# A change to a kernel

A Trainium2 kernel in Tile for eight cores. Each change is traced through the code before it is run; then its result is given, and at the end why.

## The inputs

From the reference program:

~~~python
kernel_name = 'mk_vit_tower_cls_d1_tok_img1024_r4_862aa5'
~~~

The reference program's inputs, by name, type and shape, before any split over the cores:

~~~text
x: bfloat16 [64, 3, 224, 224]
cls_tok: bfloat16 [1, 1, 256]
L0_tok_W_embed: bfloat16 [768, 256]
L0_tok_b_embed: bfloat16 [256]
L0_tok_pos_embed: bfloat16 [1, 196, 256]
L0_attn_W_qkv: bfloat16 [768, 256]
L0_attn_b_qkv: bfloat16 [768]
L0_attn_W_proj: bfloat16 [256, 256]
L0_attn_b_proj: bfloat16 [256]
L0_attn_proj_mat: bfloat16 [64, 16]
L0_ffn_gate_w: bfloat16 [256, 32]
L0_ffn_gate_b: bfloat16 [32]
L0_ffn_w1: bfloat16 [32, 256, 1024]
L0_ffn_b1: bfloat16 [32, 1024]
L0_ffn_w2: bfloat16 [32, 1024, 256]
L0_ffn_b2: bfloat16 [32, 256]
~~~

## The kernel

This version passes the check below. Parts that the changes do not touch are left out, as marked.

~~~python
from contextlib import ExitStack
import numpy as np
import ml_dtypes
import concourse.bass as bass
import concourse.tile as tile
from concourse import mybir
from concourse.replica_groups import get_cc_xor_peer_info
BF = mybir.dt.bfloat16
F32 = mybir.dt.float32
F16 = mybir.dt.float16
U32 = mybir.dt.uint32
ALU = mybir.AluOpType
ACT = mybir.ActivationFunctionType
AX = mybir.AxisListType
NT = 13
TOK = 1576
RPC = 128 * NT
CAP = 946
BIG = 100000.0
IMG = 197
ALL8 = ("core_a", "core_b", "hbm")
def input_shard_spec():
    return {
        "x": (ALL8, None, None, None),
        "L0_ffn_w1": (ALL8, None, None),
        "L0_ffn_b1": (ALL8, None),
        "L0_ffn_w2": (ALL8, None, None),
        "L0_ffn_b2": (ALL8, None),
    }
def _pairs():
    res = []
    for i in range(NT):
        n = min(128, TOK - i * 128)
        for b in range(8):
            lo = max(0, b * IMG - i * 128)
            hi = min(n, (b + 1) * IMG - i * 128)
            if hi > lo:
                res.append((i, b, lo, hi))
    return res
def _pack(nc, pool, name, parts, dt, eng):
    arr = np.ascontiguousarray(np.concatenate([p.reshape(128, -1) for p in parts.values()], axis=1))
    d = nc.inline_tensor(arr, name=name + "_c")
    t = pool.tile(list(arr.shape), dt, name=name)
    eng.dma_start(out=t[:], in_=d[:])
    res, o = {}, 0
    for k, p in parts.items():
        w = p.reshape(128, -1).shape[1]
        ap = t[:, o : o + w]
        if p.ndim == 3:
            ap = ap.rearrange("p (a b) -> p a b", b=p.shape[2])
        res[k] = ap
        o += w
    return res
class _Order:
    def __init__(self, banks):
        self.free = {}
        self.busy = {}
        self.banks = {k: [(0.0, b) for b in v] for k, v in banks.items()}
        self.jobs = []
        self.end = 0.0
        self.seq = 0
    def spawn(self, gen, prio, ready=None):
        job = [self.end + 0.2 if ready is None else ready, prio, self.seq, gen, None]
        self.seq += 1
        job[4] = next(gen)
        self.jobs.append(job)
    def alloc(self, kind):
        lst = self.banks[kind]
        k = min(range(len(lst)), key=lambda z: lst[z][0])
        return lst.pop(k)[1]
    def release(self, kind, bank):
        self.banks[kind].append((self.end + 0.15, bank))
    def run(self):
        while self.jobs:
            best = None
            for job in self.jobs:
                eng, cost, kind, cond = job[4]
                if cond is not None and not cond():
                    continue
                start = max(self.free.get(eng, 0.0), job[0])
                if kind is not None:
                    if not self.banks[kind]:
                        continue
                    start = max(start, min(t for t, _ in self.banks[kind]))
                key = (round(start / 0.15), job[1], job[2])
                if best is None or key < best[0]:
                    best = (key, start, job)
            _, start, job = best
            eng, cost = job[4][0], job[4][1]
            self.end = start + cost
            self.free[eng] = self.end
            self.busy[eng] = self.busy.get(eng, 0.0) + cost
            end = self.end
            try:
                job[4] = next(job[3])
                job[0] = end + (0.13 if job[4][0] == eng else 0.2)
            except StopIteration:
                self.jobs.remove(job)
def kernel(tc, ins, outs):
# ... lines 100 to 102 left out
    pairs = _pairs()
    pid_v = nc.vector.partition_id()
    xg = nc.dram_tensor("xg", [8, RPC, 256], BF)
    rret = nc.dram_tensor("rret", [4, 8, 1024, 256], BF)
    addd = nc.dram_tensor("addd", [2, IMG, 256], BF)
    ident_n = np.eye(128, dtype=np.float32)
    em = np.zeros((128, 4, 256), np.float32)
    for r in range(2):
        for kq in range(2):
            for hf in range(2):
                for h4 in range(4):
                    for hl in range(2):
                        em[64 * r + kq * 16 + hf * 8 + h4 * 2 + hl, kq * 2 + hf, h4 * 64 : h4 * 64 + 64] = -1.0
    pm4m = np.zeros((128, 8, 64), np.float32)
    for p in range(128):
        pm4m[p, 4 * (p // 64) + (p // 16) % 4] = 0.5
    vm = np.zeros((128, len(pairs)), np.float32)
    for k, (i, b, lo, hi) in enumerate(pairs):
        vm[lo:hi, k] = 1.0
    tokid_n = np.zeros((128, NT), np.float32)
    tval_n = np.zeros((128, NT), np.float32)
    for i in range(NT):
        for p in range(128):
            tokid_n[p, i] = p * NT + i + 1
            tval_n[p, i] = 1.0 if i * 128 + p < TOK else 0.0
    def row(v):
        return np.tile(np.asarray(v, np.float32), (128, 1))
    with (
        tc.sbuf_pool(name="const", bufs=1) as cp,
        tc.sbuf_pool(name="work", bufs=2) as wp,
        tc.sbuf_pool(name="big", bufs=1) as bigp,
    ):
        es = ExitStack()
        es2 = ExitStack()
        ep = es.enter_context(tc.sbuf_pool(name="early", bufs=1))
        psb = es.enter_context(tc.psum_pool(name="psb", bufs=1))
        banks = [psb.tile([128, 512], F32, name=f"bank{j}") for j in range(8)]
        order = _Order({"m": banks[0:7]})
        kvb = banks[7][:, 0:272].rearrange("p (a b) -> p a b", b=34)
        xs = bigp.tile([97, TOK, 16], BF, name="xs", offset=0)
        we = ep.tile([97, 8, 256], BF, name="we")
        addt = ep.tile([128, NT, 256], BF, name="addt")
        xsi = xs[:, :, :].rearrange("p (b t) x -> p b (t x)", b=8)
        wev = ins["L0_tok_W_embed"].rearrange("(q s m) e -> s q m e", s=2, m=8)
        def load_image(b, parts=(0, 1), engs=None):
            for s in parts:
                for c in range(3):
                    p0 = s * 48 + c * 16
                    src = ins["x"][b, c].rearrange("(h y) w -> y h w", y=16)[:, :, 8 * s : 224]
                    dst = xsi[p0 : p0 + 16, b, 16:].rearrange("p (h w) -> p h w", w=224)[:, :, 0 : 224 - 8 * s]
                    (engs or nc.sync).dma_start(out=dst, in_=src)
        af = addd[:, :, :].rearrange("b t e -> (b t) e")
        def load_add(i):
            n = min(128, TOK - i * 128)
            o = (i * 128) % IMG
            nc.sync.dma_start(out=addt[:n, i, :], in_=af[o : o + n])
# ... lines 159 to 163 left out
        cb = _pack(nc, cp, "cbf", {"ident": ident_n.astype(bf), "esel": em.astype(bf),
                                   "tri": np.triu(np.ones((128, 128)), 1).astype(bf)}, BF, nc.gpsimd)
        nc.scalar.dma_start(out=we[96:97, 0, :], in_=ins["L0_tok_b_embed"].rearrange("(o e) -> o e", o=1))
        load_image(0, (1,), nc.scalar)
        wqn = ep.tile([128, 6, 256], BF, name="wqn")
        nc.gpsimd.dma_start(out=wqn[:], in_=ins["L0_attn_W_qkv"].rearrange("(o p) d -> p o d", p=128))
        nc.scalar.dma_start(out=addt[0:1, 0, :], in_=cls_e)
        nc.scalar.dma_start(out=addt[1:128, 0, :], in_=pos_e[0, 0:127])
        nc.vector.memset(xs[96:97, :, 0], 1.0)
        nc.vector.memset(xsi[:, :, 0:16], 0.0)
        pmn = cp.tile([64, 16], BF, name="pmn")
        nc.gpsimd.dma_start(out=pmn[:], in_=ins["L0_attn_proj_mat"][:, :])
        bn = cp.tile([38, 128], BF, name="bn")
        nc.gpsimd.dma_start(out=bn[0:32], in_=ins["L0_ffn_b1"].rearrange("e (f p) -> (e f) p", p=128))
        nc.gpsimd.dma_start(out=bn[32:38], in_=ins["L0_attn_b_qkv"].rearrange("(o p) -> o p", p=128))
        cf = _pack(nc, cp, "cff", {
            "pm4": pm4m, "half": np.stack([np.arange(128) < 64, np.arange(128) >= 64], axis=1).astype(np.float32),
            "vmask": vm, "iota32": row(np.arange(32)), "tokid": tokid_n, "srcoff": row(np.arange(8) * RPC),
            "below": row([1.0 if c < me else 0.0 for me in range(8) for c in range(8)])}, F32, nc.gpsimd)
        bvb = cp.tile([128, 256], BF, name="bvb")
        nc.gpsimd.dma_start(out=bvb[:], in_=ins["L0_attn_b_qkv"][512:768].rearrange("(o e) -> o e", o=1).broadcast_to([128, 256]))
        nc.gpsimd.dma_start(out=addd[:, 0, :], in_=cls_e.broadcast_to([2, 256]))
        nc.gpsimd.dma_start(out=addd[:, 1:IMG, :], in_=pos_e.broadcast_to([2, 196, 256]))
        bpb = cp.tile([128, 256], BF, name="bpb")
        nc.gpsimd.dma_start(out=bpb[:], in_=ins["L0_attn_b_proj"].rearrange("(o e) -> o e", o=1).broadcast_to([128, 256]))
        wpn = ep.tile([128, 2, 256], BF, name="wpn")
        nc.gpsimd.dma_start(out=wpn[:], in_=ins["L0_attn_W_proj"].rearrange("(o p) d -> p o d", p=128))
        gbb = cp.tile([128, 32], BF, name="gbb")
        nc.gpsimd.dma_start(out=gbb[:], in_=ins["L0_ffn_gate_b"].rearrange("(o e) -> o e", o=1).broadcast_to([128, 32]))
        gw = cp.tile([128, 2, 32], BF, name="gw")
        nc.gpsimd.dma_start(out=gw[:], in_=ins["L0_ffn_gate_w"].rearrange("(k p) e -> p k e", p=128))
        ch = _pack(nc, cp, "cfh", {"iotal": row(np.arange(256)).astype(np.float16), "iotaa": row(np.arange(128)).astype(np.float16)}, F16, nc.gpsimd)
        iotal, iotaa = ch["iotal"], ch["iotaa"]
        ident, esel, tri = cb["ident"], cb["esel"], cb["tri"]
        pm4, half, vmask, iota32 = cf["pm4"], cf["half"], cf["vmask"], cf["iota32"]
        tokid, srcoff, below = cf["tokid"], cf["srcoff"], cf["below"]
        nxt = 1
        for b in range(1, 8):
            load_image(b)
            while nxt < NT and nxt * 128 < (b + 1) * IMG:
                load_add(nxt)
                nxt += 1
        onesm = cp.tile([128, 128], BF, name="onesm")
        nc.vector.memset(onesm[:], 1.0)
        eps4 = cp.tile([128, 1], F32, name="eps4")
        nc.vector.memset(eps4[:], 1e-4)
        eps6 = cp.tile([128, 1], F32, name="eps6")
        nc.vector.memset(eps6[:], 1e-6)
        mhalf = cp.tile([128, 1], F32, name="mhalf")
        nc.vector.memset(mhalf[:], -0.5)
        one1 = cp.tile([128, 1], F32, name="one1")
        nc.vector.memset(one1[:], 1.0)
        warm = cp.tile([128, 1], F32, name="warm")
        nc.scalar.activation(warm[:], eps4[:], ACT.Exp)
        wqT = ep.tile([128, 2, 768], BF, name="wqT")
        wpT = cp.tile([128, 2, 256], BF, name="wpT")
        bT = cp.tile([128, 38], F32, name="bT")
        p4 = cp.tile([128, 2, 256], BF, name="p4")
        pmr = ep.tile([64, 8, 16], BF, name="pmr")
        esel2 = ep.tile([128, 2, 4, 256], BF, name="esel2")
        def weight_prep():
            for k in range(2):
                yield ("PE", 0.5, "m", None)
                bk = order.alloc("m")
                tp = bk[:, :].bitcast(BF)
                for o in range(6):
                    nc.tensor.transpose(tp[:, o * 128 : o * 128 + 128], wqn[:, o, k * 128 : k * 128 + 128], ident)
                yield ("ACT" if k else "DVE", 0.7, None, None)
                if k:
# ... lines 233 to 235 left out
                order.release("m", bk)
            flags["wq"] = True
            yield ("DVE", 0.1, None, None)
            nc.vector.tensor_copy(pmr[:], pmn[:].rearrange("p (o d) -> p o d", o=1).broadcast_to([64, 8, 16]))
            yield ("PE", 0.2, "m", None)
            bk = order.alloc("m")
            tp = bk[:, :].bitcast(BF)
            nc.tensor.transpose(tp[:, 0:64], pmr[:].rearrange("p a b -> p (a b)"), ident[0:64, 0:64])
            nc.tensor.transpose(tp[:, 64:102], bn[:], ident[0:38, 0:38])
            yield ("DVE", 0.1, None, None)
            nc.vector.tensor_copy(bT[:], tp[:, 64:102])
            flags["bT"] = True
            yield ("DVE", 1.4, None, None)
            nc.vector.tensor_tensor(
                p4[:].rearrange("p r (h f) -> p (r h) f", h=4),
                tp[:, 0:64].rearrange("p (o f) -> p o f", o=1).broadcast_to([128, 8, 64]),
                pm4, ALU.mult)
            order.release("m", bk)
            for r in range(2):
                nc.vector.tensor_scalar(esel2[:, r], esel, half[:, r : r + 1], None, ALU.mult)
            flags["p4"] = True
            yield ("PE", 0.3, "m", None)
            bk = order.alloc("m")
            tp = bk[:, :].bitcast(BF)
            for k in range(2):
                for o in range(2):
                    nc.tensor.transpose(tp[:, k * 256 + o * 128 : k * 256 + o * 128 + 128], wpn[:, o, k * 128 : k * 128 + 128], ident)
            yield ("DVE", 0.5, None, None)
            nc.vector.tensor_copy(wpT[:].rearrange("p k d -> p (k d)"), tp[:, 0:512])
            order.release("m", bk)
        h2 = cp.tile([128, NT, 256], F32, name="h2")
        h = h2
        qpT = ep.tile([128, 8, RPC], BF, name="qpT")
        attnT = ep.tile([128, 2, RPC], BF, name="attnT")
        xn2 = cp.tile([128, NT, 256], BF, name="xn2")
        mpk = [ep.tile([128, 128], BF, name=f"mpk{i}") for i in range(6)]
        for t in mpk:
            nc.gpsimd.memset(t[:], 0.0)
        kvs = [ep.tile([128, 8, 34], BF, name=f"kvs{i}") for i in range(2)]
        for t in kvs:
            nc.gpsimd.memset(t[:], 0.0)
        vaug = ep.tile([128, len(pairs), 16, 17], BF, name="vaug")
        nc.gpsimd.tensor_copy(vaug[:, :, :, 16], vmask.rearrange("p (k o) -> p k o", o=1).broadcast_to([128, len(pairs), 16]))
        nc.gpsimd.memset(xn2[:, 12, :], 0.0)
        oh = cp.tile([128, 2, NT, 32], BF, name="oh")
        ohs = cp.tile([128, NT, 32], BF, name="ohs")
        mxv = cp.tile([128, NT, 8], F32, name="mxv")
        mxi = cp.tile([128, NT, 8], U32, name="mxi")
        ei = cp.tile([128, NT, 2], F32, name="ei")
# ... lines 285 to 288 left out
        w1s = bigp.tile([128, 4, 2, 1024], BF, name="w1s", offset=0)
        w2s = bigp.tile([128, 4, 8, 256], BF, name="w2s", offset=16384)
        b2b = bigp.tile([128, 4, 256], BF, name="b2b", offset=32768)
        flags = {}
        state = {"done": 0, "ns": 0, "hold": 0}
        def bf_bank(bank):
            return bank[:, :].bitcast(BF)
        def token_gen(i):
            n = min(128, TOK - i * 128)
            t0 = i * 128
            yield ("PE", 0.97, "m", (lambda: i < 6 or flags.get(("tok", i - 6))))
            hp = order.alloc("m")
            for m in range(8):
                kk = 97 if m == 0 else 96
                nc.tensor.matmul(hp[:n, 0:256], lhsT=xs[:kk, t0 : t0 + n, m], rhs=we[:kk, m, :], start=(m == 0), stop=False)
            nc.tensor.matmul(hp[:n, 0:256], lhsT=ident[:n, :n], rhs=addt[:n, i, :], start=False, stop=True)
            yield ("ACT", 0.27, None, None)
            nc.scalar.copy(h[:n, i, :], hp[:n, 0:256])
            order.release("m", hp)
            st = wp.tile([128, 6], F32, name="bsta", bufs=6)
            mv = wp.tile([128, 2], F32, name="bmva", bufs=6)
            rs = wp.tile([128, 2], F32, name="brsa", bufs=6)
# ... lines 311 to 319 left out
            xn = wp.tile([128, 256], BF, name="xn", bufs=6)
# ... lines 321 to 328 left out
            xT = wp.tile([128, 2, 128], BF, name="xT", bufs=6)
# ... lines 330 to 339 left out
            qkT = wp.tile([128, 4, 128], BF, name="qkT", bufs=6)
# ... lines 341 to 344 left out
            mx = wp.tile([128, 2, 2, 8], F32, name="mx", bufs=6)
            mp = mpk[i % 6]
            F = {}
            cnt_ = {"red": 0}
            def reduce_gen(kq, r):
                f = F[kq, r]
                yield ("DVE", 0.6, None, None)
                nc.vector.tensor_reduce(mx[:n, r, kq, :], f[:n].rearrange("p (h f) -> p h f", f=64), AX.X, ALU.max)
                cnt_["red"] += 1
                if kq == 0:
                    order.release("m", f)
# ... lines 356 to 376 left out
            mT = wp.tile([128, 128], BF, name="mT", bufs=6)
# ... lines 378 to 380 left out
            kp = wp.tile([128, 8, 128], BF, name="kp", bufs=6)
            parts = {"n": 0}
            def kexp_gen(r, f):
                yield ("ACT", 0.57, None, None)
                nc.scalar.activation(kp[:n, r * 4 : r * 4 + 4, :].rearrange("p a b -> p (a b)"), f[:n], ACT.Exp, bias=eps4[:n])
                order.release("m", f)
                parts["n"] += 1
                if parts["n"] == 2:
                    state["hold"] -= 1
            def qexp_gen(r, f):
                yield ("ACT", 0.57, None, None)
                nc.scalar.activation(qpT[:, r * 4 : r * 4 + 4, t0 : t0 + n],
                                     f[:].rearrange("p (a t) -> p a t", t=128)[:, :, :n], ACT.Exp, bias=eps4[:])
                order.release("m", f)
                flags["q", i] = flags.get(("q", i), 0) + 1
# ... lines 396 to 435 left out
        def bias_gen(i, n):
            yield ("POOL", 0.62, None, None)
            nc.gpsimd.tensor_tensor(h[:n, i, :], h[:n, i, :], bpb[:n], ALU.add)
            flags["h", i] = True
# ... lines 440 to 453 left out
        def image_gen(b, sub, i):
# ... lines 455 to 466 left out
            den = wp.tile([128, 16], F32, name="den", bufs=4)
            yield ("DVE", 0.08, None, None)
            nc.vector.tensor_scalar(den[:m], ndv[:, :, 16], 1e-6, None, ALU.add)
            yield ("DVE", 0.17, None, None)
            nc.vector.reciprocal(den[:m], den[:m])
            a_ = wp.tile([128, 16, 16], BF, name="attn", bufs=3)
            yield ("DVE", 0.34, None, None)
            nc.vector.tensor_tensor(a_[:m], ndv[:, :, 0:16],
                                    den[:m].rearrange("p (a o) -> p a o", o=1).broadcast_to([m, 16, 16]), ALU.mult)
            order.release("m", nd)
            yield ("PE", 0.12, "m", None)
            bk = order.alloc("m")
            tp = bf_bank(bk)
            for k in range(2):
                nc.tensor.transpose(tp[:, k * 128 : k * 128 + m], a_[:m, k * 8 : k * 8 + 8, :].rearrange("p a d -> p (a d)"), ident[:m, :m])
            yield ("ACT", 0.26, None, None)
            nc.scalar.copy(attnT[:, :, t0 : t0 + m], tp[:, 0:256].rearrange("p (k t) -> p k t", k=2)[:, :, :m])
            order.release("m", bk)
            flags["im", b] = flags.get(("im", b), 0) + 1
            while state["done"] < NT and all(flags.get(("im", p[1]), 0) == 2 for p in pairs if p[0] == state["done"]):
                order.spawn(proj_gen(state["done"]), state["done"])
                state["done"] += 1
        def proj_gen(i):
            n = min(128, TOK - i * 128)
            t0 = i * 128
            yield ("PE", 0.22, "m", lambda: flags.get(("h", i)))
            pp = order.alloc("m")
            for k in range(2):
                nc.tensor.matmul(pp[:n, 0:256], lhsT=attnT[:, k, t0 : t0 + n], rhs=wpT[:, k, :], start=(k == 0), stop=(k == 1))
            yield ("DVE", 0.33, None, None)
            nc.vector.tensor_tensor(h2[:n, i, :], pp[:n, 0:256], h[:n, i, :], ALU.add)
            order.release("m", pp)
            st = wp.tile([128, 6], F32, name="bstb", bufs=4)
            mv = wp.tile([128, 2], F32, name="bmvb", bufs=4)
            rs = wp.tile([128, 1], F32, name="brsb", bufs=4)
# ... lines 502 to 505 left out
            yield ("POOL", 0.68, None, None)
            nc.gpsimd.tensor_scalar(rs[:n], mv[:n, 1:2], 1e-5, None, ALU.add)
            nc.gpsimd.tensor_tensor(rs[:n], rs[:n], mhalf[:n], ALU.pow)
            xf = wp.tile([128, 256], F32, name="xf", bufs=3)
            if i < 10:
                yield ("POOL", 1.19, None, None)
                nc.gpsimd.tensor_scalar(xf[:n], h2[:n, i, :], mv[:n, 0:1], rs[:n], ALU.subtract, ALU.mult)
            else:
                yield ("DVE", 0.33, None, None)
                nc.vector.tensor_scalar(xf[:n], h2[:n, i, :], mv[:n, 0:1], rs[:n], ALU.subtract, ALU.mult)
            xl = wp.tile([128, 256], BF, name="xl", bufs=3)
            if i < 10:
# ... lines 518 to 526 left out
            if i in sends:
                a, b = sends[i]
                incs.append(cc.remote_dma_broadcast_einops(xgv[:, :, a:b, :], xn2[:, a:b, :], remote_sem=sem[state["ns"]],
                                                           repeat="R p t f -> S R p t f", exact_deps=True))
                state["ns"] += 1
            yield ("PE", 0.24, "m", None)
            bk = order.alloc("m")
            tp = bf_bank(bk)
            for k in range(2):
                nc.tensor.transpose(tp[:, k * 128 : k * 128 + n], xn2[:n, i, k * 128 : k * 128 + 128], ident[:n, :n])
                nc.tensor.transpose(tp[:, 256 + k * 128 : 256 + k * 128 + n], xl[:n, k * 128 : k * 128 + 128], ident[:n, :n])
            xt = wp.tile([128, 4, 128], BF, name="xt2", bufs=3)
            yield ("ACT", 0.48, None, None)
            nc.scalar.copy(xt[:, :, :n], tp[:, 0:512].rearrange("p (k t) -> p k t", k=4)[:, :, :n])
            order.release("m", bk)
            yield ("PE", 0.12, "m", None)
            lp = order.alloc("m")
            for k in range(4):
                nc.tensor.matmul(lp[:n, 0:32], lhsT=xt[:, k, :n], rhs=gw[:, k % 2, :], start=(k == 0), stop=(k == 3))
            lg = wp.tile([128, 32], F32, name="lg", bufs=3)
            yield ("DVE", 0.1, None, None)
            nc.vector.tensor_tensor(lg[:n], lp[:n, 0:32], gbb[:n], ALU.add)
            order.release("m", lp)
            yield ("DVE", 0.2, None, None)
# ... lines 551 to 558 left out
            yield ("POOL", 0.2, None, None) if on_pool else ("DVE", 0.1, None, None)
            eng.tensor_tensor(ohs[:n, i, :], oh[:n, 0, i, :], oh[:n, 1, i, :], ALU.add)
        cntall = cp.tile([128, 8, 32], F32, name="cntall")
        maprx = cp.tile([128, 2, 8, 32], F32, name="maprx")
        with tc.collective(replica_groups=[list(range(8))], shared_outs=[xg[:], cntall[:], maprx[:], rret[:]], sems=14) as cc:
# ... lines 564 to 566 left out
            incs = []
            with tc.manual_schedule(engines={mybir.EngineType.PE, mybir.EngineType.Activation, mybir.EngineType.DVE, mybir.EngineType.Pool}):
                for i in range(NT):
                    order.spawn(token_gen(i), i, 2.2 * i)
                order.spawn(weight_prep(), -1, 2.0)
                order.run()
            nc.sync.dma_start(out=b2b[:], in_=ins["L0_ffn_b2"].rearrange("(o e) d -> o e d", o=1).broadcast_to([128, 4, 256]))
            for e in range(4):
                nc.sync.dma_start(out=w1s[:, e], in_=ins["L0_ffn_w1"][e].rearrange("(k p) f -> p k f", p=128))
                nc.sync.dma_start(out=w2s[:, e], in_=ins["L0_ffn_w2"][e].rearrange("(k p) f -> p k f", p=128))
            print("ORDER", order.free)
            assert state["done"] == NT
            for z, inc in enumerate(incs):
                cc.wait_inc(sem[z], inc, acquire=[xg[:]])
            es.close()
            rp = es2.enter_context(tc.sbuf_pool(name="route", bufs=1))
            es3 = ExitStack()
            psb2 = es2.enter_context(tc.psum_pool(name="psb2", bufs=1))
            mw = es3.enter_context(tc.sbuf_pool(name="moew", bufs=2))
            banks2 = [psb2.tile([128, 512], F32, name=f"bnk{j}") for j in range(8)]
            cps, pps, mps, mps2 = banks2[0], banks2[1], banks2[2], banks2[3]
            for i in range(NT):
                nc.tensor.matmul(cps[:, 0:32], lhsT=onesm[:], rhs=ohs[:, i, :], start=(i == 0), stop=(i == NT - 1))
            cnt = rp.tile([128, 32], F32, name="cnt")
            nc.vector.tensor_copy(cnt[:], cps[:, 0:32])
            inc = cc.remote_dma_broadcast_einops(cntall[:], cnt[:], remote_sem=sem[4], repeat="R p e -> S p R e")
            cc.wait_inc(sem[4], inc, acquire=[cntall[:]])
            ohf = ohs[:].rearrange("p i e -> p (i e)")
            nc.tensor.matmul(pps[:, 0 : NT * 32], lhsT=tri, rhs=ohf, start=True, stop=False, skip_group_check=True)
            for s in range(1, NT):
                nc.tensor.matmul(pps[:, s * 32 : NT * 32], lhsT=onesm[:], rhs=ohf[:, 0 : (NT - s) * 32], start=False, stop=(s == NT - 1), skip_group_check=True)
            tmp = rp.tile([128, 2, NT, 32], F32, name="tmp")
            pkl = rp.tile([128, 2, NT], F32, name="pkl")
            pk = rp.tile([128, 2, NT], F32, name="pk")
            nc.vector.tensor_tensor(tmp[:], pps[:, 0 : NT * 32].rearrange("p (o i e) -> p o i e", o=1, e=32).broadcast_to([128, 2, NT, 32]), oh[:], ALU.mult)
            nc.vector.tensor_reduce(pkl[:], tmp[:], AX.X, ALU.add)
            ei4 = rp.tile([128, 2, NT], F32, name="ei4")
            nc.vector.tensor_scalar(ei4[:], ei[:].rearrange("p i k -> p k i"), 4.0, None, ALU.mult)
            mask = rp.tile([128, 8], F32, name="mask")
            nc.vector.tensor_copy(mask[:], below[:, bass.ds(pid_v * 8, 8)])
            wk = rp.tile([128, NT, 2], F32, name="wk")
            dl = rp.tile([128, NT], F32, name="dl")
            nc.vector.tensor_tensor(dl[:], mxv[:, :, 1], mxv[:, :, 0], ALU.subtract)
            ex = rp.tile([128, NT], F32, name="ex")
            nc.scalar.activation(ex[:], dl[:], ACT.Exp)
            nc.vector.tensor_scalar(dl[:], ex[:], 1.0, None, ALU.add)
            nc.vector.reciprocal(wk[:, :, 0], dl[:])
            nc.vector.tensor_tensor(wk[:, :, 1], ex[:], wk[:, :, 0], ALU.mult)
            bc = rp.tile([128, 32, 8], F32, name="bc")
            base = rp.tile([128, 32], F32, name="base")
            nc.vector.tensor_tensor(bc[:], cntall[:].rearrange("p c e -> p e c"), mask[:].rearrange("p (o c) -> p o c", o=1).broadcast_to([128, 32, 8]), ALU.mult)
            nc.vector.tensor_reduce(base[:], bc[:], AX.X, ALU.add)
            nc.vector.tensor_tensor(tmp[:].rearrange("p k i e -> p (k i) e"), oh[:].rearrange("p k i e -> p (k i) e"),
                                    base[:].rearrange("p (o e) -> p o e", o=1).broadcast_to([128, 2 * NT, 32]), ALU.mult)
            nc.vector.tensor_reduce(pk[:], tmp[:], AX.X, ALU.add)
            nc.vector.tensor_tensor(pk[:], pk[:], pkl[:], ALU.add)
            hi_ = rp.tile([128, 2, NT], F32, name="hi_")
            lo_ = rp.tile([128, 2, NT], F32, name="lo_")
            eh = rp.tile([128, 2, NT], F32, name="eh")
            big_ = rp.tile([128, 2, NT], F32, name="big_")
            nc.vector.tensor_scalar(hi_[:], pk[:], 1.0 / 256.0, -0.498046875, ALU.mult, ALU.add)
            nc.vector.tensor_scalar(hi_[:], hi_[:], 12582912.0, -12582912.0, ALU.add, ALU.add)
            nc.vector.tensor_scalar(big_[:], hi_[:], 3.5, 1024.0, ALU.is_gt, ALU.mult)
            nc.vector.tensor_tensor(eh[:], hi_[:], ei4[:], ALU.add)
            nc.vector.scalar_tensor_tensor(lo_[:], hi_[:], -256.0, pk[:], ALU.mult, ALU.add)
            nc.vector.tensor_tensor(eh[:], eh[:], big_[:], ALU.add)
            nlo = rp.tile([128, 2, NT], F32, name="nlo")
            nc.vector.tensor_scalar(nlo[:], lo_[:], -1.0, None, ALU.mult)
            for z in range(2 * NT):
                k, i = z // NT, z % NT
                A = mw.tile([128, 128], F16, name="A", bufs=10)
                (nc.gpsimd if z % 4 == 3 else nc.vector).tensor_scalar(A[:], iotaa, eh[:, k, i : i + 1], tokid[:, i : i + 1], ALU.is_equal, ALU.mult)
                B = mw.tile([128, 256], F16, name="B", bufs=10)
                if z % 5 in (2, 4):
                    D = mw.tile([128, 256], F16, name="D", bufs=4)
                    nc.scalar.activation(D[:], iotal, ACT.Abs, bias=nlo[:, k, i : i + 1])
                    nc.scalar.activation(B[:], D[:], ACT.Relu, bias=one1[:], scale=-1.0)
                else:
                    nc.vector.tensor_scalar(B[:], iotal, lo_[:, k, i : i + 1], None, ALU.is_equal)
                n = min(128, TOK - i * 128)
                for half_ in range(2):
                    nc.tensor.matmul((mps if half_ == 0 else mps2)[:, 0:128], lhsT=B[:n, half_ * 128 : half_ * 128 + 128],
                                     rhs=A[:n], start=(z == 0), stop=(z == 2 * NT - 1))
            mapl = rp.tile([128, 32, 4, 2], F32, name="mapl")
            nc.vector.tensor_copy(mapl[:, :, :, 0], mps[:, 0:128].rearrange("p (e j) -> p e j", j=4))
            nc.scalar.copy(mapl[:, :, :, 1], mps2[:, 0:128].rearrange("p (e j) -> p e j", j=4))
            inc = cc.remote_dma_broadcast_einops(maprx[:, 0], mapl[:].rearrange("p (s e) j h -> p s (e j h)", s=8), remote_sem=sem[5],
                                                 rearrange="R p S f -> S p R f")
            cc.wait_inc(sem[5], inc, acquire=[maprx[:, 0]])
            jf = rp.tile([128, 2, NT], F32, name="jf")
            rk = rp.tile([128, 2, NT], F32, name="rk")
            ridx = rp.tile([128, 2, NT], U32, name="ridx")
            nc.vector.tensor_scalar(jf[:], ei4[:], 0.0625, -0.375, ALU.mult, ALU.add)
            nc.vector.tensor_scalar(jf[:], jf[:], 12582912.0, -12582912.0, ALU.add, ALU.add)
            nc.vector.scalar_tensor_tensor(rk[:], ei4[:], 2048.0, pk[:], ALU.mult, ALU.add)
            nc.vector.scalar_tensor_tensor(rk[:], jf[:], -31744.0, rk[:], ALU.mult, ALU.add)
            nc.vector.tensor_scalar(big_[:], pk[:], float(CAP) - 0.5, BIG, ALU.is_gt, ALU.mult)
            nc.vector.tensor_tensor(ridx[:], rk[:], big_[:], ALU.add)
            nc.vector.scalar_tensor_tensor(maprx[:, 1], maprx[:, 0], 0.5, srcoff.rearrange("p (c o) -> p c o", o=1).broadcast_to([128, 8, 32]),
                                           ALU.is_gt, ALU.mult)
            gs = rp.tile([128, 32], F32, name="gs")
            nc.vector.tensor_reduce(gs[:], maprx[:].rearrange("p z c f -> p f (z c)"), AX.X, ALU.add)
            gidx = rp.tile([128, 32], U32, name="gidx")
            nc.vector.tensor_scalar(gidx[:], gs[:], 1.0, -1.0, ALU.max, ALU.add)
            xgf = xg[:].rearrange("r t f -> (r t) f")
            order = _Order({"m": banks2})
            span = ((0, 512), (512, CAP))
            ready = {}
            def gather_gen(e, a, xeT):
                xe = mw.tile([128, 256], BF, name="xe", bufs=6)
                yield ("POOL", 0.97, None, lambda: e < 2 or ready.get(("w2", e - 2)))
                nc.gpsimd.indirect_dma_start(
                    out=xe[:], out_offset=None, in_=xgf,
                    in_offset=bass.IndirectOffsetOnAxis(ap=gidx[:, e * 8 + a : e * 8 + a + 1], axis=0))
                order.spawn(xt_gen(e, a, xe, xeT), e, order.end + 2.3)
                if a < 7:
                    order.spawn(gather_gen(e, a + 1, xeT), e, order.end)
                elif e < 3:
                    start(e + 1)
            def xt_gen(e, a, xe, xeT):
                yield ("PE", 0.12, "m", None)
                bk = order.alloc("m")
                tp = bf_bank(bk)
                for k in range(2):
                    nc.tensor.transpose(tp[:, k * 128 : k * 128 + 128], xe[:, k * 128 : k * 128 + 128], ident)
                yield ("DVE", 0.2, None, None)
                nc.vector.tensor_copy(xeT[:, :, a * 128 : a * 128 + 128], tp[:, 0:256].rearrange("p (k t) -> p k t", k=2))
                order.release("m", bk)
                ready["x", e, a // 4] = ready.get(("x", e, a // 4), 0) + 1
            def w1_gen(e, g, xeT, hT):
                c0, c1 = span[g]
                for f in range(8):
                    yield ("PE", 0.43, "m", lambda: ready.get(("x", e, g)) == 4)
                    hp = order.alloc("m")
                    for k in range(2):
                        nc.tensor.matmul(hp[:, 0 : c1 - c0], lhsT=w1s[:, e, k, f * 128 : f * 128 + 128], rhs=xeT[:, k, c0:c1],
                                         start=(k == 0), stop=(k == 1))
                    order.spawn(gelu_gen(e, g, f, hp, hT), e)
            def gelu_gen(e, g, f, hp, hT):
                c0, c1 = span[g]
                yield ("ACT", 0.55, None, None)
                nc.scalar.activation(hT[:, f, c0:c1], hp[:, 0 : c1 - c0], ACT.Gelu, bias=bT[:, e * 8 + f : e * 8 + f + 1])
                order.release("m", hp)
                ready["h", e, g] = ready.get(("h", e, g), 0) + 1
                if ready["h", e, g] == 8:
                    order.spawn(w2_gen(e, g, hT), e)
            def w2_gen(e, g, hT):
                ye = mw.tile([128, 4, 256], BF, name="ye", bufs=3)
                if g == 1:
                    yield ("DVE", 0.1, None, None)
                    nc.vector.memset(ye[:, 3, :], 0.0)
                for a in range(4 * g, 4 * g + 4):
                    n = min(128, CAP - a * 128)
                    yield ("PE", 0.86, "m", None)
                    yp = order.alloc("m")
                    for f in range(8):
                        nc.tensor.matmul(yp[:n, 0:256], lhsT=hT[:, f, a * 128 : a * 128 + n], rhs=w2s[:, e, f, :], start=(f == 0), stop=(f == 7))
                    order.spawn(out_gen(e, a, n, yp, ye), e)
                if g == 1:
                    ready["w2", e] = True
            rinc = {}
            def out_gen(e, a, n, yp, ye):
                g = a // 4
                yield ("DVE", 0.34, None, None)
                nc.vector.tensor_tensor(ye[:n, a % 4, :], yp[:n, 0:256], b2b[:n, e, :], ALU.add)
                order.release("m", yp)
                ready["s", e, g] = ready.get(("s", e, g), 0) + 1
                if ready["s", e, g] == 4:
                    order.spawn(back_gen(e, g, ye), -1)
            def back_gen(e, g, ye):
                yield ("POOL", 0.3, None, None)
                dst = rret[e].rearrange("j (a p) f -> j p a f", p=128)[:, :, 4 * g : 4 * g + 4, :]
                rinc[e, g] = cc.remote_dma_broadcast_einops(dst, ye[:], remote_sem=sem[6 + 2 * e + g],
                                                            repeat="R p a f -> S R p a f", exact_deps=True)
            ys = rp.tile([128, 2, NT, 256], BF, name="ys")
            def zero_gen():
                for k in range(2):
                    yield ("DVE", 1.8, None, None)
                    nc.vector.memset(ys[:, k], 0.0)
            def start(e):
                xeT = mw.tile([128, 2, 1024], BF, name="xeT")
                hT = mw.tile([128, 8, CAP], BF, name="hT")
                order.spawn(gather_gen(e, 0, xeT), e, order.end)
                for g in range(2):
                    order.spawn(w1_gen(e, g, xeT, hT), e + 0.1 * g)
            with tc.manual_schedule(engines={mybir.EngineType.PE, mybir.EngineType.Activation, mybir.EngineType.DVE, mybir.EngineType.Pool}):
                start(0)
                order.spawn(zero_gen(), 9, 20.0)
                order.run()
            print("ORDER2", order.free, order.busy)
            for e in range(4):
                for g in range(2):
                    cc.wait_inc(sem[6 + 2 * e + g], rinc[e, g], acquire=[rret[e, :, 512 * g : 512 * g + 512, :]])
        es3.close()
        lp_ = es2.enter_context(tc.sbuf_pool(name="late", bufs=1, reuse_waits="tile"))
        fin = lp_.tile([128, 8, NT, 256], BF, name="fin")
        o = lp_.tile([128, NT, 256], BF, name="o")
        with tc.collective(replica_groups=[list(range(8))], shared_outs=[fin[:]], sems=4) as cc:
# ... lines 765 to 769 left out
            for i in range(NT):
                n = min(128, TOK - i * 128)
                acc = h2[:n, i, :]
                for k in range(2):
                    nc.gpsimd.indirect_dma_start(
                        out=ys[:n, k, i, :], out_offset=None, in_=rrf,
                        in_offset=bass.IndirectOffsetOnAxis(ap=ridx[:n, k, i : i + 1], axis=0), bounds_check=32 * 1024 - 1, oob_is_err=False)
                    dst = h2[:n, i, :] if k == 0 else o[:n, i, :]
                    nc.vector.scalar_tensor_tensor(dst, ys[:n, k, i, :], wk[:n, i, k : k + 1], acc, ALU.mult, ALU.add)
                if i in pieces:
                    a, b, z = pieces[i]
                    r1 = min(TOK, b * 128)
                    SP = mybir.EngineType.SP
                    for arm in tc.SwitchCoreId([mybir.EngineType.Pool, SP], n=128):
# ... lines 784 to 794 left out
                        cc.wait_inc(sem[z], total, acquire=[fin[:, 1:8, a:b, :]])
                        full = min(b, 12)
                        for c in range(8):
                            src = o[:] if c == 0 else fin[:, c]
                            nc.sync.dma_start(out=of[c * TOK + a * 128 : c * TOK + full * 128].rearrange("(t p) f -> p t f", p=128), in_=src[:, a:full, :])
                            if b == NT:
                                nc.sync.dma_start(out=of[c * TOK + 1536 : c * TOK + TOK], in_=src[0 : TOK - 1536, 12, :])
        es2.close()
~~~

## The check

Each version is built for the chip and then run in the instruction-level simulator with its race detector on. The run must end, and the outputs must be finite and agree with the reference within bounds. A version can fail by a data race, a semaphore race, a deadlock, NaN or inf, wrong values, a read of memory that it has not written, or a refusal by the build. The simulator fills memory that was never written with NaN and refuses most reads of bytes that still belong to an earlier tile. Tile gives a tile its slot at its first write; tiles of one tag take their slots in the order in which the code first writes them, while other ready work may be reordered; a deadlock over slots is found when the kernel is built. The race detector takes semaphore waits and drains, with what follows from them, as order. Queue order serves between TensorE's matmuls and transposes, except in the row-tile case below; on another engine it does not order a compute instruction's write after an earlier compute instruction's read, whatever the distance. It also counts as data races, when nothing orders them, two engines on one PSUM bank and 32-partition quadrant, reads included; two matmuls from different row tiles of one tiling mode into one bank and quadrant; and two Pool instructions in which different Q7 cores both read or both write the same 16 partitions, the cores being counted from each operand's start partition. A wait on an engine's compute instruction covers its earlier compute instructions. Most reads of SBUF or PSUM bytes last written under another tensor's name are refused, padding included.

## Change 1, to the kernel above

~~~diff
--- before.py
+++ after.py
@@ -179,6 +179,7 @@
         cf = _pack(nc, cp, "cff", {
             "pm4": pm4m, "half": np.stack([np.arange(128) < 64, np.arange(128) >= 64], axis=1).astype(np.float32),
             "vmask": vm, "iota32": row(np.arange(32)), "tokid": tokid_n, "srcoff": row(np.arange(8) * RPC),
+            "thr": row(np.tile(np.arange(8) * 128.0 + 0.5, 4)),
             "below": row([1.0 if c < me else 0.0 for me in range(8) for c in range(8)])}, F32, nc.gpsimd)
         bvb = cp.tile([128, 256], BF, name="bvb")
         nc.gpsimd.dma_start(out=bvb[:], in_=ins["L0_attn_b_qkv"][512:768].rearrange("(o e) -> o e", o=1).broadcast_to([128, 256]))
@@ -196,7 +197,7 @@
         iotal, iotaa = ch["iotal"], ch["iotaa"]
         ident, esel, tri = cb["ident"], cb["esel"], cb["tri"]
         pm4, half, vmask, iota32 = cf["pm4"], cf["half"], cf["vmask"], cf["iota32"]
-        tokid, srcoff, below = cf["tokid"], cf["srcoff"], cf["below"]
+        tokid, srcoff, below, thr = cf["tokid"], cf["srcoff"], cf["below"], cf["thr"]
         nxt = 1
         for b in range(1, 8):
             load_image(b)
@@ -653,6 +654,17 @@
             inc = cc.remote_dma_broadcast_einops(maprx[:, 0], mapl[:].rearrange("p (s e) j h -> p s (e j h)", s=8), remote_sem=sem[5],
                                                  rearrange="R p S f -> S p R f")
             cc.wait_inc(sem[5], inc, acquire=[maprx[:, 0]])
+            kept = rp.tile([128, 4], F32, name="kept")
+            wid = rp.tile([128, 4, 10], U32, name="wid")
+            nc.vector.tensor_reduce(kept[:], cntall[:].rearrange("p c (j e) -> p j e c", e=4)[:, bass.ds(pid_v, 1), :, :].rearrange("p o e c -> p (o e) c"), AX.X, ALU.add)
+            nc.vector.tensor_scalar(kept[:], kept[:], float(CAP), None, ALU.min)
+            wf = rp.tile([128, 4, 10], F32, name="wf")
+            nc.vector.tensor_scalar(wf[:, :, 0], kept[:], 512.0, 16.0, ALU.min, ALU.max)
+            nc.vector.tensor_scalar(wf[:, :, 1], kept[:], -512.0, 16.0, ALU.add, ALU.max)
+            nc.vector.tensor_tensor(wf[:, :, 2:10], kept[:].rearrange("p (e o) -> p e o", o=1).broadcast_to([128, 4, 8]),
+                                    thr.rearrange("p (e a) -> p e a", a=8), ALU.is_gt)
+            nc.vector.tensor_scalar(wf[:, :, 2:10], wf[:, :, 2:10], 240.0, 16.0, ALU.mult, ALU.add)
+            nc.vector.tensor_copy(wid[:], wf[:])
             jf = rp.tile([128, 2, NT], F32, name="jf")
             rk = rp.tile([128, 2, NT], F32, name="rk")
             ridx = rp.tile([128, 2, NT], U32, name="ridx")
@@ -696,11 +708,12 @@
             def w1_gen(e, g, xeT, hT):
                 c0, c1 = span[g]
                 for f in range(8):
-                    yield ("PE", 0.43, "m", lambda: ready.get(("x", e, g)) == 4)
+                    yield ("PE", 0.43, "m", lambda: ready.get(("x", e, g)) == 4 and ready.get(("r", e, 0)) and ready.get(("r", e, 1)))
                     hp = order.alloc("m")
+                    sr = nc.tensor.shape_register(e % 2 * 10 + g)
                     for k in range(2):
-                        nc.tensor.matmul(hp[:, 0 : c1 - c0], lhsT=w1s[:, e, k, f * 128 : f * 128 + 128], rhs=xeT[:, k, c0:c1],
-                                         start=(k == 0), stop=(k == 1))
+                        nc.tensor.matmul(hp[:, 0 : c1 - c0].shape_from_register(sr), lhsT=w1s[:, e, k, f * 128 : f * 128 + 128],
+                                         rhs=xeT[:, k, c0:c1].shape_from_register(sr), start=(k == 0), stop=(k == 1))
                     order.spawn(gelu_gen(e, g, f, hp, hT), e)
             def gelu_gen(e, g, f, hp, hT):
                 c0, c1 = span[g]
@@ -712,18 +725,22 @@
                     order.spawn(w2_gen(e, g, hT), e)
             def w2_gen(e, g, hT):
                 ye = mw.tile([128, 4, 256], BF, name="ye", bufs=3)
-                if g == 1:
-                    yield ("DVE", 0.1, None, None)
-                    nc.vector.memset(ye[:, 3, :], 0.0)
                 for a in range(4 * g, 4 * g + 4):
-                    n = min(128, CAP - a * 128)
-                    yield ("PE", 0.86, "m", None)
+                    yield ("PE", 0.86, "m", lambda: ready.get(("r", e, 2 + a)))
                     yp = order.alloc("m")
+                    sr = nc.tensor.shape_register(e % 2 * 10 + 2 + a)
                     for f in range(8):
-                        nc.tensor.matmul(yp[:n, 0:256], lhsT=hT[:, f, a * 128 : a * 128 + n], rhs=w2s[:, e, f, :], start=(f == 0), stop=(f == 7))
-                    order.spawn(out_gen(e, a, n, yp, ye), e)
+                        nc.tensor.matmul(yp[:, 0:256].shape_from_register(sr), lhsT=hT[:, f, a * 128 : a * 128 + 128],
+                                         rhs=w2s[:, e, f, :].shape_from_register(sr), start=(f == 0), stop=(f == 7))
+                    order.spawn(out_gen(e, a, 128, yp, ye), e)
                 if g == 1:
                     ready["w2", e] = True
+            def width_gen(e):
+                for j in range(10):
+                    yield ("PE", 0.3, None, lambda: e < 2 or ready.get(("w2", e - 2)))
+                    v = nc.tensor.value_load(wid[0:1, e, j : j + 1], min_val=16, max_val=512)
+                    nc.tensor.move_shape([nc.tensor.shape_register(e % 2 * 10 + j)], [[(1, v), (1, 1), (1, 1), (1, 1)]])
+                    ready["r", e, j] = True
             rinc = {}
             def out_gen(e, a, n, yp, ye):
                 g = a // 4
@@ -743,9 +760,13 @@
                 for k in range(2):
                     yield ("DVE", 1.8, None, None)
                     nc.vector.memset(ys[:, k], 0.0)
+            hTs = [mw.tile([128, 8, 1024], BF, name=f"hT{z}", bufs=1) for z in range(2)]
+            for t in hTs:
+                nc.gpsimd.memset(t[:, :, CAP:1024], 0.0)
             def start(e):
                 xeT = mw.tile([128, 2, 1024], BF, name="xeT")
-                hT = mw.tile([128, 8, CAP], BF, name="hT")
+                hT = hTs[e % 2]
+                order.spawn(width_gen(e), e, order.end)
                 order.spawn(gather_gen(e, 0, xeT), e, order.end)
                 for g in range(2):
                     order.spawn(w1_gen(e, g, xeT, hT), e + 0.1 * g)
~~~

### Trace

1. The diff, in order.
- `cf` gains `"thr"` (32 fp32 columns, 128 B per partition), unpacked as `thr`.
- After the `sem[5]` wait: new `kept`, `wid`, `wf` in `rp`, computed on VectorE from `cntall` and `thr`.
- `w1_gen`: the matmul output and moving operand take their width from PE shape register `e%2*10+g`, and the condition also needs two `("r", e, j)` flags.
- `w2_gen`: the `ye[:, 3, :]` memset goes, `n` becomes 128, and the width comes from register `e%2*10+2+a`.
- `width_gen`: ten loads per expert from `wid` into shape registers.
- `hT` becomes two named tiles of 1024 columns, with columns 946:1024 zeroed by Pool. `start` spawns `width_gen`.

2. Are the counts right? `cntall` is `[p, 8 cores, 32 experts]`. The view `p j e c` with `ds(pid_v, 1)` gives this core's four experts, and X reduces over the eight sources. The map is split by `"p (s e) j h -> p s (e j h)"`, so expert 4s+e belongs to core s, which agrees. `cntall` landed under its own name at the `sem[4]` wait. `kept` is capped at 946.
 Sample widths for kept = 788: column 0 is 512, column 1 is 276, and block flags a = 0..6 (788 > 768.5) give 256 while a = 7 (896.5) gives 16. For kept = 946: 512, 434, and all blocks 256. All ten `wf` columns are written before `nc.vector.tensor_copy(wid[:], wf[:])`. These are exact integers, so the arithmetic closes.

3. Are `thr` and the register loads sound? `thr` is part of the `cff` tile filled by one DMA. `wid` is written before the manual schedule, and `value_load` reads it under that name. Registers for e and e+2 coincide. The rewrite waits for `ready.get(("w2", e - 2))`, set after the last `w2_gen` matmul of that expert has been emitted on the same PE stream, so every user precedes the rewrite in the program. Ten steps of 0.3 per expert hold no bank, and their condition needs nothing of expert e, so the ordering loop cannot block on them. The Trainium skill does not describe these register calls.

4. Does `hT` hold written bytes where `w2_gen` reads? For a = 7 it reads columns 896:1024. GELU writes up to 946 and the Pool memset supplies 946:1024 under the same tile, so this closes. Reuse by e+2 is a write after reads of the same tile, which Tile's tracking sees.

5. Does the removed `ye` memset leave a gap? `out_gen` now runs with n = 128, so each of the four blocks is written in all 128 rows before `back_gen`. This closes provided `yp` itself is readable.

6. Space: `mw` sums to A 2560, B 5120, D 2048, xe 3072, xeT 8192, hTs 32768, ye 6144, which is 59904 B. The later `fin` plus `o` are 53248 + 6656 = 59904 B beside the same `rp`, so the larger `hT` does not exceed what the late phase already takes. `rp` and `cp` grow by well under 1 KiB.

7. Who writes the PSUM columns that GELU reads? The matmul writes `hp[:, 0 : c1 - c0].shape_from_register(sr)`, that is, columns 0:v. The consumer is unchanged: `nc.scalar.activation(hT[:, f, c0:c1], hp[:, 0 : c1 - c0], ...)`, which reads 512 columns for g = 0 and 434 for g = 1. With kept = 788, group 1 writes 276 columns and GELU reads 434. The Trainium skill's PSUM page says that a `first_mm` matmul clears bits over the bank, not data, so columns 276:434 keep whatever was there.

8. Could an earlier write under the same `bnk` name have filled them? Writers before the expert phase: bnk0 has 32 columns (`cps`), bnk1 416 (`pps`), bnk2 and bnk3 128 each, and bnk4 to bnk7 none. The bytes beyond belong to the earlier `psb` tiles or were never written. A full 512-column write comes only from group 0 with kept ≥ 512.

9. Run the bank rotation for e = 0. Gathers end every 0.97 and each transpose is ready 2.3 later: about 3.3, 4.2, 5.2, 6.2, taking bnk0 to bnk3. Group 0 starts near 6.3: f0 takes bnk4, f1 bnk5, f2 bnk6, xt a=4 bnk7, f3 bnk0, xt a=5 bnk1, f4 bnk2. The next f or transpose takes bnk3, then bnk4, bnk5, bnk7 and bnk6 as they free. A transpose fills 256 bf16, which is 128 fp32 columns. Four transposes thus mix with eight matmuls, and the eight group 0 writes do not reach every bank. In this estimate bnk1 gets only the transpose over its 416 `pps` columns.

10. Then group 1's eight matmuls rotate over the banks. On bnk1 GELU reads to column 434, of which 416:434 have no write under `bnk1` unless kept ≥ 930 or so. If the missed bank is bnk3, the hole is far larger. The cost model decides which bank is missed, so the exact one is an estimate.

11. What if a core's e = 0 expert has kept < 512? Then even f0 on bnk4 writes fewer than 512 columns and GELU reads the remainder of a bank this pool never wrote. That case fails on the first GELU. The counts average 12608·2/32 = 788, and eight cores each bring a different expert, so this is possible too.

12. `out_gen` has the same pattern: it reads `yp[:n, 0:256]` after a 16-column write when a block is empty. By then most banks hold at least 256 columns from earlier matmuls, so this comes later and is weaker.

13. Would the values matter otherwise? Slots past `kept` are not addressed by any `ridx`, so stale finite data would stay harmless in the result. The danger is the read itself, since the check refuses bytes last written under another tensor's name.

14. Weighing: counts, registers, `hT`, `ye` and space close. The fault met first is the GELU read of columns that the narrowed matmul does not write, on a bank whose tail still belongs to the `psb` tiles or was never written. It needs only one core and one bank without an earlier full write, which the rotation makes very likely. The forecast is a refused read in expert 0.

Verdict before the run: it reads memory that it has not written, or goes out of bounds (chance of passing: 13 in 100).

### Result

The version read memory that it had not written, or went out of bounds.

~~~text
concourse.bass_interp.WorkerFailure: Worker process crashed during simulation: 1 (exit code 1), 2 (exit code 1), 3 (exit code 1), 4 (exit code 1), 5 (exit code 1), 6 (exit code 1), 7 (exit code 1), 8 (exit code 1)
Worker 1 raised RuntimeError: Attempt to read data for psum tensor bnk1_2303 (id: 10) accessed memory that's potentially conflicting with
- bank1_112 (line 139, id: 2)
(The other workers' errors are in this exception's `raised`, and on stderr.)
~~~

## Trying a fix

Steps 7 to 10 found this fault. Worker 1's read of bnk1_2303 (id 10) meets bytes still owned by bank1_112 (id 2, line 139). Each bnk tile needs all 512 columns written once under its own name, which also covers the narrowed yp reads of step 12.

~~~diff
--- before.py
+++ after.py
@@ -586,4 +586,6 @@
             mw = es3.enter_context(tc.sbuf_pool(name="moew", bufs=2))
             banks2 = [psb2.tile([128, 512], F32, name=f"bnk{j}") for j in range(8)]
+            for t in banks2:
+                nc.vector.memset(t[:], 0.0)
             cps, pps, mps, mps2 = banks2[0], banks2[1], banks2[2], banks2[3]
             for i in range(NT):
~~~

Eight whole-bank memsets precede every user of the bnk tiles, so the tail behind a narrow matmul is zero or finite older data, and no ridx addresses those slots. The memsets stand outside the manual schedules, where Tile orders them against the matmuls, and take no new space. First matmuls carry start, so the zeros disturb no sum. What remains is a second fault in the shape registers or the reused hT tiles that the early stop hid. Chance of passing: 72 in 100.

The patched version passed the check.

The run confirms that the refused read is gone and that the check meets no second fault; the patched version was not run on a chip. For the check the patch cures the fault. It keeps the whole change but adds eight VectorE writes, which the first user of each bank must await. Another place is the GELU read, narrowed to the matmul's width; the `hT` columns then left out would need writes of their own, and the static `yp` read of `out_gen` would still need its 256 columns written.

## Why change 1 failed

A matmul whose width comes from a shape register writes only that many columns, and a reader with a static width takes the rest as it stands. Refusing bytes last written under another tensor's name is a rule of the check. Before the change each matmul wrote exactly the columns that `gelu_gen` and `out_gen` read, so older names never mattered.

A chip does not track names. The stale columns of `hp` feed only `hT` columns past `kept`, and those of `yp` only blocks without a kept row, hence output rows past `kept`, which in-range ranks do not address. Stale finite data there is harmless.

On a chip. Only the checker objects to this; by the code and the pages no harm to the result on a chip follows (not run).

The trace in hindsight. The forecast before the first run was right. Step 3 takes more from `("w2", e - 2)` than the flag guarantees: it is set after the last matmul of group 1 alone, and nothing makes it wait for those of group 0, which only the estimated order puts earlier. Step 7 decided the forecast, and step 8 gave the owner, the `psb` tiles. Step 9's rotation is an estimate whose bank happens to match; the message names the bank, not the turn of the rotation that took it. Step 10's "unless kept ≥ 930 or so" is only near: group 1's width is `kept` less 512, so reaching column 434 needs `kept` = 946, the cap. Step 12 ranks `out_gen` as later and weaker; on the bank in the message its 256 columns lie inside the 416 that `pps` wrote, so the refused read is GELU's. The patched version still has both static reads, now over bytes written under the same names. Its pass also bears out that the counts, registers, `hT`, `ye` and space close for the check.

To carry over. When a matmul's output width becomes a runtime value, check every reader of that PSUM tile that keeps a static width, and ask whether the columns the matmul leaves out were written at all, and under which tensor name last.
